# A change to a kernel

A Trainium2 kernel in Tile for eight cores. Each change is traced through the code before it is run; then its result is given, and at the end why.

## The inputs

From the reference program:

~~~python
kernel_name = 'mk_seq_preln_d1_jaxref_r8_8ba3ef'
~~~

The reference program's inputs, by name, type and shape, before any split over the cores:

~~~text
L0_attn_x: bfloat16 [4, 1024, 128]
L0_attn_Wq: bfloat16 [128, 128]
L0_attn_bq: bfloat16 [128]
L0_attn_Wk: bfloat16 [128, 128]
L0_attn_bk: bfloat16 [128]
L0_attn_Wv: bfloat16 [128, 128]
L0_attn_bv: bfloat16 [128]
L0_attn_Wo: bfloat16 [128, 128]
L0_attn_bo: bfloat16 [128]
L0_ffn_Wg: bfloat16 [128, 8]
L0_ffn_Ws1: bfloat16 [128, 256]
L0_ffn_Ws3: bfloat16 [128, 256]
L0_ffn_Ws2: bfloat16 [256, 128]
L0_ffn_We1: bfloat16 [8, 128, 256]
L0_ffn_We3: bfloat16 [8, 128, 256]
L0_ffn_We2: bfloat16 [8, 256, 128]
~~~

## The kernel

This version passes the check below.

~~~python
from contextlib import ExitStack
import ml_dtypes
import numpy as np
from concourse import bass, mybir
BF = mybir.dt.bfloat16
FH = mybir.dt.float16
F32 = mybir.dt.float32
ACT = mybir.ActivationFunctionType
ALU = mybir.AluOpType
ENG = mybir.EngineType
EPS = 1e-5
H, NS = 16, 4
MASKED = -60000.0
SCALE = 1.0 / float(np.sqrt(8.0))
def input_shard_spec():
    return {"L0_attn_x": (("core_a", "core_b"), None, None)}
def kernel(tc, ins, outs):
    nc = tc.nc
    out = outs[0]
    x = ins["L0_attn_x"]
    par = nc.gpsimd.partition_id() & 1
    par_pe = {}
    k = np.arange(128)[:, None]
    i = np.arange(64)[None, :]
    masks = np.stack([np.where(k <= 2 * i + p, 0.0, MASKED) for p in range(2)], 0).astype(np.float16)
    mask_d = nc.inline_tensor(masks, name="causal_masks")
    hm = np.zeros((128, H, 128), np.float16)
    for h in range(H):
        hm[8 * h : 8 * h + 8, h, :] = 1.0
    hm_d = nc.inline_tensor(hm, name="head_masks")
    eyes = np.stack([np.eye(128, dtype=ml_dtypes.bfloat16).view(np.float16), np.eye(128, dtype=np.float16)], 1)
    id_d = nc.inline_tensor(eyes, name="idents_bf_fh")
    sel = np.zeros((8, 8, 128), np.float16)
    for e in range(8):
        sel[e, e, :] = 1.0
    sel_d = nc.inline_tensor(sel, name="expert_sel")
    with ExitStack() as st:
        cp = st.enter_context(tc.sbuf_pool(name="const", bufs=1))
        wk = st.enter_context(tc.sbuf_pool(name="work", bufs=2))
        pp = st.enter_context(tc.sbuf_pool(name="probs", bufs=8))
        sm = st.enter_context(tc.sbuf_pool(name="small", bufs=4))
        psS = st.enter_context(tc.psum_pool(name="psS", bufs=2))
        psA = st.enter_context(tc.psum_pool(name="psA", bufs=1))
        tl = st.enter_context(tc.sbuf_pool(name="tail", bufs=8))
        x4 = st.enter_context(tc.sbuf_pool(name="x2", bufs=NS))
        psH = st.enter_context(tc.psum_pool(name="psH", bufs=2))
        x_sb = cp.tile([128, 8, 128], BF, name="x_sb")
        xv = x[0].rearrange("(s p) d -> p s d", p=128)
        idents = cp.tile([128, 2, 128], FH, name="idents")
        ident, idh = idents[:, 0, :].bitcast(BF), idents[:, 1, :]
        wraw = cp.tile([128, 4, 128], BF, name="wraw")
        bqk = cp.tile([128, 2], BF, name="bqk")
        hmask = cp.tile([128, H, 128], FH, name="hmask")
        bvo = cp.tile([128, 2, 128], BF, name="bvo")
        cmask = cp.tile([128, 64], FH, name="cmask")
        xq = cp.tile([128, NS, 128], BF, name="xq")
        wg = cp.tile([128, 8], BF, name="wg")
        esel = cp.tile([8, 8, 128], FH, name="esel")
        w1 = cp.tile([128, 9, 256], BF, name="w1")
        w3 = cp.tile([128, 9, 256], BF, name="w3")
        w2 = cp.tile([128, 9, 2, 128], BF, name="w2")
        def attn_in(nm):
            return ins["L0_attn_" + nm]
        def ffn_in(nm):
            return ins["L0_ffn_" + nm]
        nc.sync.dma_start(out=x_sb[:, 0:2, :], in_=xv[:, 0:2, :])
        nc.scalar.dma_start(out=idents[:], in_=id_d[:, :, :])
        nc.sync.dma_start(out=wraw[:, 0, :], in_=attn_in("Wq")[:, :])
        nc.scalar.dma_start(out=wraw[:, 1, :], in_=attn_in("Wk")[:, :])
        nc.sync.dma_start(out=hmask[:, 0:8, :], in_=hm_d[:, 0:8, :])
        nc.sync.dma_start(out=bqk[:, 0:1], in_=attn_in("bq")[:, None])
        nc.sync.dma_start(out=bqk[:, 1:2], in_=attn_in("bk")[:, None])
        nc.gpsimd.dma_start(out=cmask[:], in_=mask_d[bass.ds(par, 1), :, :].rearrange("o k i -> (o k) i"))
        nc.sync.dma_start(out=x_sb[:, 2:4, :], in_=xv[:, 2:4, :])
        nc.sync.dma_start(out=wraw[:, 2, :], in_=attn_in("Wv")[:, :])
        nc.sync.dma_start(out=bvo[:, 0, :], in_=attn_in("bv")[None, :].to_broadcast([128, 128]))
        nc.sync.dma_start(out=hmask[:, 8:16, :], in_=hm_d[:, 8:16, :])
        nc.sync.dma_start(out=x_sb[:, 4:8, :], in_=xv[:, 4:8, :])
        nc.sync.dma_start(out=wraw[:, 3, :], in_=attn_in("Wo")[:, :])
        nc.sync.dma_start(out=bvo[:, 1, :], in_=attn_in("bo")[None, :].to_broadcast([128, 128]))
        nc.gpsimd.dma_start(
            out=xq[:], in_=x[0].rearrange("(j p t) d -> p j t d", p=128, t=2)[:, :, bass.ds(par, 1), :].rearrange("p j t d -> p j (t d)")
        )
        nc.sync.dma_start(out=wg[:], in_=ffn_in("Wg")[:, :])
        nc.sync.dma_start(out=esel[:], in_=sel_d[:, :, :])
        nc.sync.dma_start(out=w1[:, 8, :], in_=ffn_in("Ws1")[:, :])
        nc.sync.dma_start(out=w3[:, 8, :], in_=ffn_in("Ws3")[:, :])
        nc.sync.dma_start(out=w2[:, 8], in_=ffn_in("Ws2").rearrange("(c f) d -> f c d", f=128))
        nc.sync.dma_start(out=w1[:, 0:8, :], in_=ffn_in("We1").rearrange("e d f -> d e f"))
        nc.sync.dma_start(out=w3[:, 0:8, :], in_=ffn_in("We3").rearrange("e d f -> d e f"))
        for c in range(2):
            nc.sync.dma_start(out=w2[:, 0:8, c, :], in_=ffn_in("We2").rearrange("e (c f) d -> c f e d", f=128)[c])
        nhalf = cp.tile([128, 8], F32, name="nhalf")
        vaug = cp.tile([128, 8, H, 9], BF, name="vaug")
        bqkf = cp.tile([128, 2], F32, name="bqkf")
        idf = cp.tile([128, 128], F32, name="idf")
        wT = cp.tile([128, 3, 128], BF, name="wT")
        woT = cp.tile([128, 128], F32, name="woT")
        epst = cp.tile([128, 1], F32, name="epst")
        xn = cp.tile([128, 8, 128], FH, name="xn")
        xT = cp.tile([128, 8, 128], FH, name="xT")
        kT = cp.tile([128, 8, 128], FH, name="kT")
        qm = [cp.tile([128, H, 128], FH, name=f"qm{j}") for j in range(NS)]
        mv = cp.tile([128, 8, 2], F32, name="mv")
        rstd = cp.tile([128, 8], F32, name="rstd")
        xb = cp.tile([128, NS, 128], F32, name="xb")
        osb = [cp.tile([128, 128], BF, name=f"osb{j}") for j in range(NS)]
        every = [cp.tile([128, 8, 128], BF, name=f"every{j}") for j in range(NS)]
        xTq = xT[:].rearrange("p s t -> p (s t)").rearrange("p (j i t) -> p j i t", j=NS, t=2)
        sched = tc.manual_schedule(engines={ENG.PE, ENG.Activation, ENG.DVE, ENG.Pool})
        st.enter_context(sched)
        qs = {}
        def bn(src, mvt):
            stt = sm.tile([128, 6], F32, name="bnst")
            nc.vector.bn_stats(stt[:], src)
            nc.vector.bn_aggr(mvt, stt[:])
        def p_stats(j):
            stt = sm.tile([128, 2, 6], F32, name="bnst2")
            for n in range(2):
                nc.vector.bn_stats(stt[:, n, :], x_sb[:, 2 * j + n, :])
            for n in range(2):
                nc.vector.bn_aggr(mv[:, 2 * j + n, :], stt[:, n, :])
        def p_rstd_pool(j):
            sl = slice(2 * j, 2 * j + 2)
            ve = sm.tile([128, 2], F32, name="ve")
            nc.vector.tensor_scalar_add(ve[:], mv[:, sl, 1], EPS)
            nc.gpsimd.tensor_tensor(rstd[:, sl], ve[:], nhalf[:, 0:2], ALU.pow)
        def p_xn(j, eng):
            for s in (2 * j, 2 * j + 1):
                eng.tensor_scalar(xn[:, s, :], x_sb[:, s, :], mv[:, s, 0:1], rstd[:, s : s + 1], ALU.subtract, ALU.mult)
        def p_xT_mm(j):
            pt = psH.tile([128, 2, 128], FH, tag="hg", name="pt")
            for s in (2 * j, 2 * j + 1):
                nc.tensor.transpose(pt[:, s - 2 * j, :], xn[:, s, :], idh)
            return pt
        def p_xT_cp(j, pt):
            nc.vector.tensor_copy(xT[:, 2 * j : 2 * j + 2, :], pt[:])
        def p_qk_mm(j):
            pk = psH.tile([128, 512], F32, tag="hg", name="pk")
            nc.tensor.matmul(pk[:, 0:128], wT[:, 0, :], xTq[:, j, :, bass.ds(par_pe[0], 1)], start=True, stop=True)
            nc.tensor.matmul(pk[:, 256:512], wT[:, 1, :], xT[:, 2 * j : 2 * j + 2, :], start=True, stop=True)
            return pk
        def p_qk_cp(j, pk):
            q = wk.tile([128, 128], FH, name="q")
            qs[j] = q
            nc.vector.tensor_scalar_add(q[:], pk[:, 0:128], bqkf[:, 0:1])
            kp = pk[:, 256:512].rearrange("p (s t) -> p s t", s=2)
            kt = kT[:, 2 * j : 2 * j + 2, :]
            if j < 2:
                nc.scalar.activation(kt, kp, ACT.Identity, bias=bqkf[:, 1:2])
            else:
                nc.vector.tensor_scalar_add(kt, kp, bqkf[:, 1:2])
        def p_qm(j, eng, h0, n):
            eng.tensor_tensor(qm[j][:, h0 : h0 + n, :], qs[j][:].unsqueeze(1).to_broadcast([128, n, 128]), hmask[:, h0 : h0 + n, :], ALU.mult)
        def p_v_mm(j):
            pv_ = psH.tile([128, 2, 128], F32, tag="hg", name="pvp")
            for s in (2 * j, 2 * j + 1):
                nc.tensor.matmul(pv_[:, s - 2 * j, :], xT[:, s, :], wT[:, 2, :], start=True, stop=True)
            return pv_
        def p_v_cp(j, pv_):
            for s in (2 * j, 2 * j + 1):
                nc.vector.tensor_tensor(
                    vaug[:, s, :, 0:8],
                    pv_[:, s - 2 * j, :].rearrange("p (h d) -> p h d", h=H),
                    bvo[:, 0, :].rearrange("p (h d) -> p h d", h=H),
                    ALU.add,
                )
        def p_wT_mm(n):
            pw = psH.tile([128, 128], BF, tag="hg", name="pw")
            nc.tensor.transpose(pw[:], wraw[:, n, :], ident)
            return pw
        def p_wT_cp(n, pw):
            nc.vector.tensor_copy(woT[:] if n == 3 else wT[:, n, :], pw[:])
        units = []
        for j in range(NS):
            order = [2 * j, 2 * j + 1] + list(range(2 * j))
            for kb in order:
                if kb == 2 * j + 1:
                    units.append((j, kb, list(range(16)), 64))
                else:
                    units.append((j, kb, list(range(8)), 0))
                    units.append((j, kb, list(range(8, 16)), 0))
        n_u = len(units)
        s_tiles, p_tiles, pv_t = {}, {}, {}
        last_of = {j: max(u for u in range(n_u) if units[u][0] == j) for j in range(NS)}
        pv_left = {j: sum(len(un[2]) for un in units if un[0] == j) for j in range(NS)}
        pv_first = {j: True for j in range(NS)}
        def e_qk(u):
            j, kb, heads, c0 = units[u]
            n = len(heads)
            s = psS.tile([128, 1024], F32, tag="S", name="S")
            s_tiles[u] = s
            for g in range(2):
                hs = heads[g * n // 2 : (g + 1) * n // 2]
                m = kb >= 2 * j
                nc.tensor.matmul(
                    s[:, 512 * g : 512 * (g + 1)], kT[:, kb, :], qm[j][:, hs[0] : hs[-1] + 1, c0:128], start=True, stop=not m
                )
                if m:
                    sv = s[:, 512 * g : 512 * (g + 1)].rearrange("p (h q) -> p h q", h=n // 2)[:, :, 0:64]
                    nc.tensor.matmul(sv, idh, cmask[:].unsqueeze(1).to_broadcast([128, n // 2, 64]), start=False, stop=True)
        def e_exp(u):
            j, kb, heads, c0 = units[u]
            n, w = len(heads), 128 - c0
            p = pp.tile([128, n, w], BF, tag="P", name="P")
            p_tiles[u] = p
            nc.scalar.activation(p[:], s_tiles.pop(u)[:].rearrange("p (h q) -> p h q", h=n), ACT.Exp, scale=SCALE)
        def e_pv(u):
            j, kb, heads, c0 = units[u]
            if j not in pv_t:
                pv_t[j] = psA.tile([128, H, 9], F32, tag="pv", name="pv")
            p = p_tiles.pop(u)
            for a, h in enumerate(heads):
                pv_left[j] -= 1
                nc.tensor.matmul(
                    pv_t[j][c0:128, h, :], p[:, a, :], vaug[:, kb, h, :], start=pv_first[j], stop=pv_left[j] == 0, skip_group_check=True
                )
                pv_first[j] = False
        x1s, x2Ts, ys = {}, {}, {}
        def misc(shape, dt, name):
            return psA.tile(shape, dt, tag="misc", name=name)
        attn = {}
        def normalise(j):
            pv = pv_t[j]
            rl = sm.tile([128, H], F32, name="rl")
            a = wk.tile([128, H, 8], F32, name="a")
            attn[j] = a
            return [
                lambda: nc.vector.reciprocal(rl[:], pv[:, :, 8]),
                lambda: nc.vector.tensor_tensor(a[:], pv[:, :, 0:8], rl[:].unsqueeze(2).to_broadcast([128, H, 8]), ALU.mult),
            ]
        def g_post(j):
            a = attn[j]
            aT = wk.tile([128, 128], F32, name="aT")
            pt = []
            def tr_a():
                pt.append(misc([128, 128], F32, "pat"))
                nc.tensor.transpose(pt[0][:], a[:].rearrange("p h d -> p (h d)"), idf[:])
            yield [tr_a, lambda: nc.vector.tensor_copy(aT[:], pt[0][:])]
            po = misc([128, 128], F32, "po")
            nc.tensor.matmul(po[:], aT[:], woT[:], start=True, stop=True)
            yield None
            x1 = tl.tile([128, 128], F32, tag="x1", name="x1")
            x1s[j] = x1
            mv2 = sm.tile([128, 2], F32, name="mv2")
            stt = sm.tile([128, 6], F32, name="bnst")
            ve = sm.tile([128, 1], F32, name="ve2")
            yield [
                lambda: nc.vector.tensor_tensor(x1[:], po[:], xb[:, j, :], ALU.add),
                lambda: nc.vector.bn_stats(stt[:], x1[:]),
                lambda: nc.vector.bn_aggr(mv2[:], stt[:]),
                lambda: nc.vector.tensor_scalar_add(ve[:], mv2[:, 1:2], EPS),
            ]
            r2 = sm.tile([128, 1], F32, name="r2")
            nc.gpsimd.tensor_tensor(r2[:], ve[:], nhalf[:, 0:1], ALU.pow)
            yield None
            xn2 = wk.tile([128, 128], FH, name="xn2")
            x2T = x4.tile([128, 9, 128], FH, tag="x2T", name="x2T")
            x2Ts[j] = x2T
            pt2 = []
            def tr_x():
                pt2.append(misc([128, 128], FH, "pt2"))
                nc.tensor.transpose(pt2[0][:], xn2[:], idh)
            yield [
                lambda: nc.vector.tensor_scalar(xn2[:], x1[:], mv2[:, 0:1], r2[:], ALU.subtract, ALU.mult),
                tr_x,
                lambda: nc.vector.tensor_copy(x2T[:, 8, :], pt2[0][:]),
            ]
            pg = misc([128, 8], F32, "pg")
            pgs[j] = pg
            nc.tensor.matmul(pg[:], x2T[:, 8, :], wg[:], start=True, stop=True)
            yield None
        pgs, ths = {}, {}
        def e_gate(j):
            ths[j] = sm.tile([128, 8], F32, name="th")
            nc.scalar.activation(ths[j][:], pgs.pop(j)[:], ACT.Tanh, scale=0.5)
        def topk(th, dt):
            g = sm.tile([128, 8], F32, name="g")
            m8 = sm.tile([128, 8], F32, name="m8")
            den = sm.tile([128, 1], F32, name="den")
            rest = sm.tile([128, 8], F32, name="rest")
            rden = sm.tile([128, 1], F32, name="rden")
            seln = sm.tile([128, 8], F32, name="seln")
            wgt = sm.tile([128, 8], dt, name="wgt")
            return wgt, [
                lambda: nc.vector.tensor_scalar(g[:], th[:], 0.5, 0.5, ALU.mult, ALU.add),
                lambda: nc.vector.max(m8[:], g[:]),
                lambda: nc.vector.memset(m8[:, 2:8], -1.0),
                lambda: nc.vector.tensor_tensor(den[:], m8[:, 0:1], m8[:, 1:2], ALU.add),
                lambda: nc.vector.match_replace(rest[:], m8[:], g[:], 0.0),
                lambda: nc.vector.reciprocal(rden[:], den[:]),
                lambda: nc.vector.tensor_tensor(seln[:], g[:], rest[:], ALU.subtract),
                lambda: nc.vector.tensor_scalar(wgt[:], seln[:], rden[:], None, ALU.mult),
            ]
        def g_route(j):
            wgt, ops = topk(ths[j], FH)
            yield ops[:4]
            yield None
            yield ops[4:]
            pwt = misc([8, 128], FH, "pwt")
            nc.tensor.transpose(pwt[:], wgt[:], idh)
            yield None
            wgT = sm.tile([8, 128], FH, name="wgT")
            yield [lambda: nc.vector.tensor_copy(wgT[:], pwt[:])]
            x2T = x2Ts[j]
            for c in range(2):
                pb = misc([128, 4, 128], F32, "pb")
                for e in range(4):
                    nc.tensor.matmul(pb[:, e, :], esel[:, 4 * c + e, :], wgT[:], start=True, stop=True)
                yield None
                yield [
                    lambda pb=pb, c=c: nc.vector.tensor_tensor(
                        x2T[:, 4 * c : 4 * c + 4, :], pb[:], x2T[:, 8, :].unsqueeze(1).to_broadcast([128, 4, 128]), ALU.mult
                    )
                ]
            yield None
        def mm_h(o, j, e):
            for f in range(2):
                nc.tensor.matmul(o[:, f, :], w1[:, e, 128 * f : 128 * f + 128], x2Ts[j][:, 8, :], start=True, stop=True)
        def mm_g(o, j, e):
            for f in range(2):
                nc.tensor.matmul(o[:, f, :], w3[:, e, 128 * f : 128 * f + 128], x2Ts[j][:, e, :], start=True, stop=True)
        def mm_y(j, b, e, first, last):
            for f in range(2):
                nc.tensor.matmul(ys[j][:], b[:, f, :], w2[:, e, f, :], start=first and f == 0, stop=last and f == 1)
        prods = {}
        def wide_h(s, j, es):
            for n, e in enumerate(es):
                mm_h(s[:, n], j, e)
        def wide_g(s, j, es):
            for n, e in enumerate(es):
                mm_g(s[:, n], j, e)
        def wide_silu(h, es):
            a = tl.tile([128, len(es), 2, 128], BF, tag="tsilu", name="tsilu")
            nc.scalar.activation(a[:], h[:, 0 : len(es)], ACT.Silu)
            return a
        def wide_prod(a, g, j, es, k):
            b = tl.tile([128, len(es), 2, 128], BF, tag="tprod", name="tprod")
            nc.vector.scalar_tensor_tensor(b[:], a[:], k, g[:, 0 : len(es)], ALU.mult, ALU.mult)
            for n, e in enumerate(es):
                prods[j, e] = b[:, n]
        JOBS = ((8,), (0, 1), (2, 3), (4, 5), (6, 7))
        def phase2():
            jobs = [(j, es) for j in range(NS) for es in JOBS]
            post = g_post(NS - 1)
            route = None
            def post_dve():
                nonlocal route
                if pgs:
                    e_gate(NS - 1)
                    route = g_route(NS - 1)
                for op in next(route or post, None) or ():
                    op()
            def post_pe():
                next(route or post, None)
            def e_y(j, es):
                if es == JOBS[0]:
                    ys[j] = psA.tile([128, 128], F32, tag="misc" if j == 2 else "pv", name="y")
                for e in es:
                    mm_y(j, prods[j, e], e, e == 8, e == 7)
                if es == JOBS[-1]:
                    nc.vector.scalar_tensor_tensor(osb[j][:], ys[j][:], 1.0 / 3.0, x1s[j][:], ALU.mult, ALU.add)
                    send(j)
            for op in normalise(NS - 1):
                op()
            for n, (j, es) in enumerate(jobs):
                if n % 3 < 2:
                    s = psS.tile([128, 2, 2, 2, 128], F32, tag="S", name="hgw")
                    h, g = s[:, 0], s[:, 1]
                else:
                    h, g = [psH.tile([128, 2, 2, 128], F32, tag="hg", name="hgw2")[:] for _ in range(2)]
                wide_h(h, j, es)
                wide_g(g, j, es)
                a = wide_silu(h, es)
                if n >= 2:
                    e_y(*jobs[n - 2])
                post_dve()
                post_pe()
                wide_prod(a, g, j, es, 1.0)
            for n in (2, 1):
                e_y(*jobs[-n])
        ov = out.rearrange("b (j p t) d -> j p b t d", j=NS, t=2)
        def send(j):
            inc = cc.remote_dma_broadcast_einops(every[j][:], osb[j][:], remote_sem=cc.sems[j], repeat="R p f -> S p R f")
            cc.wait_inc(cc.sems[j], inc, acquire=[every[j][:]])
            nc.sync.dma_start(out=ov[j], in_=every[j][:].rearrange("p (b t) d -> p b t d", t=2))
        cc = st.enter_context(tc.collective(replica_groups=[list(range(8))], shared_outs=[e[:] for e in every], sems=NS))
        warm = cp.tile([128, 512], FH, name="warm")
        nc.vector.memset(warm[:], 0.0)
        nc.vector.memset(epst[:], EPS)
        nc.gpsimd.memset(nhalf[:], -0.5)
        nc.gpsimd.memset(vaug[:, :, :, 8:9], 1.0)
        nc.gpsimd.tensor_copy(idf[:], ident)
        wps = psA.tile([128, 512], F32, tag="misc", name="wps")
        def warm_up(n, w=512):
            for _ in range(n):
                nc.tensor.matmul(wps[:, 0:w], warm[:, 0:128], warm[:, 0:w], start=True, stop=True)
        warm_up(4)
        par_pe[0] = nc.tensor.partition_id() & 1
        warm_up(1)
        p_stats(0)
        sd = sm.tile([128, 2], F32, name="sd")
        nc.scalar.activation(sd[:], mv[:, 0:2, 1], ACT.Sqrt, bias=epst[:])
        nc.vector.reciprocal(rstd[:, 0:2], sd[:])
        pw = psH.tile([128, 2, 128], BF, tag="hg", name="pwqk")
        for n in range(2):
            nc.tensor.transpose(pw[:, n, :], wraw[:, n, :], ident)
            warm_up(3, 128)
        nc.scalar.copy(wT[:, 0:2, :], pw[:])
        nc.scalar.preload_act_table(ACT.Exp)
        p_xn(0, nc.vector)
        pt = p_xT_mm(0)
        warm_up(4, 128)
        p_xT_cp(0, pt)
        p_stats(1)
        p_rstd_pool(1)
        nc.vector.tensor_copy(bqkf[:], bqk[:])
        pk = p_qk_mm(0)
        warm_up(4)
        p_qk_cp(0, pk)
        p_qm(0, nc.vector, 0, 4)
        p_qm(0, nc.vector, 4, 4)
        e_qk(0)
        p_xn(1, nc.vector)
        pt = p_xT_mm(1)
        p_qm(0, nc.vector, 8, 8)
        e_qk(1)
        p_xT_cp(1, pt)
        pk = p_qk_mm(1)
        e_exp(0)
        e_exp(1)
        p_qk_cp(1, pk)
        e_qk(2)
        pw = p_wT_mm(2)
        p_qm(1, nc.vector, 0, 4)
        p_qm(1, nc.vector, 4, 4)
        p_wT_cp(2, pw)
        def g_prologue():
            yield [lambda: p_stats(2), lambda: p_rstd_pool(2)]
            pvp0 = p_v_mm(0)
            yield None
            yield [lambda: p_v_cp(0, pvp0), lambda: p_qm(1, nc.vector, 8, 8)]
            pw = p_wT_mm(3)
            yield None
            nc.gpsimd.tensor_tensor(xb[:], xq[:], bvo[:, 1, :].unsqueeze(1).to_broadcast([128, NS, 128]), ALU.add)
            yield [lambda: p_xn(2, nc.vector), lambda: p_wT_cp(3, pw)]
            pvp1 = p_v_mm(1)
            pt2 = p_xT_mm(2)
            yield None
            yield [lambda: p_xT_cp(2, pt2), lambda: p_v_cp(1, pvp1)]
            pk2 = p_qk_mm(2)
            yield None
            yield [lambda: p_qk_cp(2, pk2), lambda: p_stats(3), lambda: p_rstd_pool(3)]
            pvp2 = p_v_mm(2)
            yield None
            p_qm(2, nc.gpsimd, 0, 4)
            yield [lambda: p_v_cp(2, pvp2)]
            yield None
            p_qm(2, nc.gpsimd, 4, 4)
            yield [lambda: p_xn(3, nc.vector)]
            yield None
            p_qm(2, nc.gpsimd, 8, 4)
            yield []
            pt3 = p_xT_mm(3)
            yield None
            p_qm(2, nc.gpsimd, 12, 4)
            yield [lambda: p_xT_cp(3, pt3)]
            yield None
            yield []
            pk3 = p_qk_mm(3)
            yield None
            yield [lambda: p_qk_cp(3, pk3)]
            yield None
            p_qm(3, nc.gpsimd, 0, 4)
            yield []
            pvp3 = p_v_mm(3)
            yield None
            yield [lambda: p_v_cp(3, pvp3)]
            for g in range(4, H, 4):
                p_qm(3, nc.gpsimd, g, 4)
                yield None
                yield []
            yield None
        def g_slot_post(j):
            yield from g_post(j)
            yield from g_route(j)
        def resume(queue):
            while queue:
                r = next(queue[0], "end")
                if r != "end":
                    return r
                queue.pop(0)
            return None
        def weave(streams):
            streams = [list(x) for x in streams if x]
            while streams:
                for x in streams:
                    x.pop(0)()
                streams = [x for x in streams if x]
        pros, posts = [g_prologue()], []
        pend_pv, phase, fin = [], "dve", []
        for u in range(n_u):
            if u > 1:
                e_exp(u)
            for j in list(pgs):
                e_gate(j)
            if 3 <= u + 1 < n_u:
                e_qk(u + 1)
            fresh = any(w >= 0 and units[w][0] != units[u][0] for w in (u - 1, u - 2))
            pend_pv.append((u + (3 if fresh else 2 if u < 8 else 1), u))
            streams = [normalise(j) for j in fin]
            posts.extend(g_slot_post(j) for j in fin)
            fin = []
            for dl, v in sorted(pend_pv):
                if dl <= u:
                    e_pv(v)
                    pend_pv.remove((dl, v))
                    if pv_left[units[v][0]] == 0 and units[v][0] < NS - 1:
                        fin.append(units[v][0])
            if phase == "dve" and posts:
                streams.append(resume(posts))
                phase = "pe" if posts else "dve"
            streams = [[f for x in streams if x for f in x], resume(pros)]
            weave(streams)
            if phase == "pe":
                resume(posts)
                phase = "dve"
            resume(pros)
        nc.scalar.preload_act_table_set("silu_and_others")
        for dl, v in sorted(pend_pv):
            e_pv(v)
        assert not posts
        phase2()
~~~

## The check

Each version is built for the chip and then run in the instruction-level simulator with its race detector on. The run must end, and the outputs must be finite and agree with the reference within bounds. A version can fail by a data race, a semaphore race, a deadlock, NaN or inf, wrong values, a read of memory that it has not written, or a refusal by the build. The simulator fills memory that was never written with NaN and refuses most reads of bytes that still belong to an earlier tile. Tile gives a tile its slot at its first write; tiles of one tag take their slots in the order in which the code first writes them, while other ready work may be reordered; a deadlock over slots is found when the kernel is built.

## Change 1, to the kernel above

~~~diff
--- before.py
+++ after.py
@@ -231,12 +231,12 @@
             ]
         def g_post(j):
             a = attn[j]
+            yield []
+            pt = misc([128, 128], F32, "pat")
+            nc.tensor.transpose(pt[:], a[:].rearrange("p h d -> p (h d)"), idf[:])
+            yield None
             aT = wk.tile([128, 128], F32, name="aT")
-            pt = []
-            def tr_a():
-                pt.append(misc([128, 128], F32, "pat"))
-                nc.tensor.transpose(pt[0][:], a[:].rearrange("p h d -> p (h d)"), idf[:])
-            yield [tr_a, lambda: nc.vector.tensor_copy(aT[:], pt[0][:])]
+            yield [lambda: nc.vector.tensor_copy(aT[:], pt[:])]
             po = misc([128, 128], F32, "po")
             nc.tensor.matmul(po[:], aT[:], woT[:], start=True, stop=True)
             yield None
@@ -257,15 +257,11 @@
             xn2 = wk.tile([128, 128], FH, name="xn2")
             x2T = x4.tile([128, 9, 128], FH, tag="x2T", name="x2T")
             x2Ts[j] = x2T
-            pt2 = []
-            def tr_x():
-                pt2.append(misc([128, 128], FH, "pt2"))
-                nc.tensor.transpose(pt2[0][:], xn2[:], idh)
-            yield [
-                lambda: nc.vector.tensor_scalar(xn2[:], x1[:], mv2[:, 0:1], r2[:], ALU.subtract, ALU.mult),
-                tr_x,
-                lambda: nc.vector.tensor_copy(x2T[:, 8, :], pt2[0][:]),
-            ]
+            yield [lambda: nc.vector.tensor_scalar(xn2[:], x1[:], mv2[:, 0:1], r2[:], ALU.subtract, ALU.mult)]
+            pt2 = misc([128, 128], FH, "pt2")
+            nc.tensor.transpose(pt2[:], xn2[:], idh)
+            yield None
+            yield [lambda: nc.vector.tensor_copy(x2T[:, 8, :], pt2[:])]
             pg = misc([128, 8], F32, "pg")
             pgs[j] = pg
             nc.tensor.matmul(pg[:], x2T[:, 8, :], wg[:], start=True, stop=True)
@@ -293,6 +289,8 @@
                 lambda: nc.vector.tensor_scalar(wgt[:], seln[:], rden[:], None, ALU.mult),
             ]
         def g_route(j):
+            yield []
+            yield None
             wgt, ops = topk(ths[j], FH)
             yield ops[:4]
             yield None
@@ -342,20 +340,10 @@
         JOBS = ((8,), (0, 1), (2, 3), (4, 5), (6, 7))
         def phase2():
             jobs = [(j, es) for j in range(NS) for es in JOBS]
-            post = g_post(NS - 1)
-            route = None
-            def post_dve():
-                nonlocal route
-                if pgs:
-                    e_gate(NS - 1)
-                    route = g_route(NS - 1)
-                for op in next(route or post, None) or ():
-                    op()
-            def post_pe():
-                next(route or post, None)
+            posts.append(g_slot_post(NS - 1))
             def e_y(j, es):
                 if es == JOBS[0]:
-                    ys[j] = psA.tile([128, 128], F32, tag="misc" if j == 2 else "pv", name="y")
+                    ys[j] = psA.tile([128, 128], F32, tag="pv", name="y")
                 for e in es:
                     mm_y(j, prods[j, e], e, e == 8, e == 7)
                 if es == JOBS[-1]:
@@ -363,20 +351,32 @@
                     send(j)
             for op in normalise(NS - 1):
                 op()
+            prev = None
             for n, (j, es) in enumerate(jobs):
                 if n % 3 < 2:
                     s = psS.tile([128, 2, 2, 2, 128], F32, tag="S", name="hgw")
                     h, g = s[:, 0], s[:, 1]
                 else:
                     h, g = [psH.tile([128, 2, 2, 128], F32, tag="hg", name="hgw2")[:] for _ in range(2)]
+                if state["posts"] == "pe" and posts:
+                    resume(posts)
+                    state["posts"] = "dve"
+                for i in list(pgs):
+                    e_gate(i)
                 wide_h(h, j, es)
                 wide_g(g, j, es)
                 a = wide_silu(h, es)
                 if n >= 2:
                     e_y(*jobs[n - 2])
-                post_dve()
-                post_pe()
-                wide_prod(a, g, j, es, 1.0)
+                if posts:
+                    for op in resume(posts) or ():
+                        op()
+                    state["posts"] = "pe"
+                if prev:
+                    wide_prod(*prev)
+                prev = (a, g, j, es, 1.0)
+            assert not posts
+            wide_prod(*prev)
             for n in (2, 1):
                 e_y(*jobs[-n])
         ov = out.rearrange("b (j p t) d -> j p b t d", j=NS, t=2)
@@ -435,44 +435,40 @@
         p_qm(1, nc.vector, 0, 4)
         p_qm(1, nc.vector, 4, 4)
         p_wT_cp(2, pw)
+        pvp = p_v_mm(0)
+        p_qm(1, nc.vector, 8, 8)
+        p_stats(2)
+        p_rstd_pool(2)
+        p_v_cp(0, pvp)
+        p_xn(2, nc.vector)
         def g_prologue():
-            yield [lambda: p_stats(2), lambda: p_rstd_pool(2)]
-            pvp0 = p_v_mm(0)
-            yield None
-            yield [lambda: p_v_cp(0, pvp0), lambda: p_qm(1, nc.vector, 8, 8)]
+            yield []
+            pt2 = p_xT_mm(2)
             pw = p_wT_mm(3)
             yield None
             nc.gpsimd.tensor_tensor(xb[:], xq[:], bvo[:, 1, :].unsqueeze(1).to_broadcast([128, NS, 128]), ALU.add)
-            yield [lambda: p_xn(2, nc.vector), lambda: p_wT_cp(3, pw)]
+            yield [lambda: p_xT_cp(2, pt2), lambda: p_wT_cp(3, pw)]
+            pk2 = p_qk_mm(2)
             pvp1 = p_v_mm(1)
-            pt2 = p_xT_mm(2)
-            yield None
-            yield [lambda: p_xT_cp(2, pt2), lambda: p_v_cp(1, pvp1)]
-            pk2 = p_qk_mm(2)
-            yield None
-            yield [lambda: p_qk_cp(2, pk2), lambda: p_stats(3), lambda: p_rstd_pool(3)]
+            yield None
+            yield [lambda: p_qk_cp(2, pk2), lambda: p_v_cp(1, pvp1)]
+            p_qm(2, nc.gpsimd, 0, 4)
+            p_qm(2, nc.gpsimd, 4, 4)
             pvp2 = p_v_mm(2)
             yield None
-            p_qm(2, nc.gpsimd, 0, 4)
-            yield [lambda: p_v_cp(2, pvp2)]
-            yield None
-            p_qm(2, nc.gpsimd, 4, 4)
+            yield [lambda: p_v_cp(2, pvp2), lambda: p_stats(3)]
+            p_qm(2, nc.gpsimd, 8, 4)
+            p_qm(2, nc.gpsimd, 12, 4)
+            p_rstd_pool(3)
+            yield None
             yield [lambda: p_xn(3, nc.vector)]
-            yield None
-            p_qm(2, nc.gpsimd, 8, 4)
-            yield []
             pt3 = p_xT_mm(3)
             yield None
-            p_qm(2, nc.gpsimd, 12, 4)
             yield [lambda: p_xT_cp(3, pt3)]
-            yield None
-            yield []
             pk3 = p_qk_mm(3)
             yield None
             yield [lambda: p_qk_cp(3, pk3)]
-            yield None
             p_qm(3, nc.gpsimd, 0, 4)
-            yield []
             pvp3 = p_v_mm(3)
             yield None
             yield [lambda: p_v_cp(3, pvp3)]
@@ -498,36 +494,44 @@
                     x.pop(0)()
                 streams = [x for x in streams if x]
         pros, posts = [g_prologue()], []
-        pend_pv, phase, fin = [], "dve", []
+        pend_pv, fin = [], []
+        state = {"pros": "dve", "posts": "dve"}
+        def pe_phase(name, queue):
+            if state[name] == "pe" and queue:
+                resume(queue)
+                state[name] = "dve"
+                return []
+            if queue:
+                r = resume(queue)
+                if queue:
+                    state[name] = "pe"
+                return r or []
+            return []
         for u in range(n_u):
+            for j in list(pgs):
+                e_gate(j)
             if u > 1:
                 e_exp(u)
-            for j in list(pgs):
-                e_gate(j)
             if 3 <= u + 1 < n_u:
                 e_qk(u + 1)
-            fresh = any(w >= 0 and units[w][0] != units[u][0] for w in (u - 1, u - 2))
-            pend_pv.append((u + (3 if fresh else 2 if u < 8 else 1), u))
             streams = [normalise(j) for j in fin]
             posts.extend(g_slot_post(j) for j in fin)
             fin = []
+            post_ops = pe_phase("posts", posts)
+            if state["posts"] == "dve" and posts:
+                post_ops = pe_phase("posts", posts)
+            weave([pe_phase("pros", pros)])
+            weave([[f for x in streams for f in x]])
+            weave([post_ops])
+            fresh = any(w >= 0 and units[w][0] != units[u][0] for w in (u - 1, u - 2))
+            pend_pv.append((u + (3 if fresh else 2 if u < 8 else 1), u))
             for dl, v in sorted(pend_pv):
                 if dl <= u:
                     e_pv(v)
                     pend_pv.remove((dl, v))
                     if pv_left[units[v][0]] == 0 and units[v][0] < NS - 1:
                         fin.append(units[v][0])
-            if phase == "dve" and posts:
-                streams.append(resume(posts))
-                phase = "pe" if posts else "dve"
-            streams = [[f for x in streams if x for f in x], resume(pros)]
-            weave(streams)
-            if phase == "pe":
-                resume(posts)
-                phase = "dve"
-            resume(pros)
         nc.scalar.preload_act_table_set("silu_and_others")
         for dl, v in sorted(pend_pv):
             e_pv(v)
-        assert not posts
         phase2()
~~~

### Trace

Step 1. Hunks in order.
- `g_post` head: the `pat` transpose (tag misc) becomes its own PE stage behind an empty `yield []`, and `aT` is created afterwards.
- `g_post` tail: the `xn2`, `pt2` transpose and `x2T[:, 8]` copy are split over stages.
- `g_route`: one empty pair is put in front.
- `phase2`: the queue `posts` replaces `post`/`route`. All `y` tiles take tag pv, and `wide_prod` is deferred by one job.
- Before the loop: `p_v_mm(0)`, `p_qm(1, 8, 8)`, `p_stats(2)`, `p_rstd_pool(2)`, `p_v_cp(0)` and `p_xn(2)` are hoisted, and `g_prologue` is regrouped.
- Main loop: `pe_phase` and `state` arrive, e_gate goes before e_exp, normalise and post work go before e_pv, and `assert not posts` moves.

Step 2. Stage count of `g_slot_post`, as pairs D (list) and P (None). D1 empty/P1 pat; D2 aT/P2 po; D3 x1/P3 r2; D4 xn2/P4 pt2; D5 x2T/P5 pg; D6 empty/P6; D7 ops[:4]/P7; D8 ops[4:]/P8 pwt; D9 wgT/P9 pb0; D10/P10 pb1; D11/P11. That is 11 strictly alternating pairs, so `state["posts"]` cannot slip out of parity. When a generator ends, `resume` pops it inside a D call, and the next one starts with `yield []`.

Step 3. Units per j are 3, 7, 11 and 15, so n_u = 36: j=0 has u 0-2, j=1 3-9, j=2 10-20, j=3 21-35. Deadlines: unit 2 at 4, unit 3 at 6, unit 9 at 10, unit 10 at 13, unit 20 at 21, unit 21 at 24. So fin is filled at u=4, 10 and 21, and normalise runs at u=5, 11 and 22. The next pv tile is first written at 6, 13 and 24. Tag pv has one slot, and each reader is emitted before the next writer.

Step 4. Does a post stage read `a` before normalise writes it? At u=5, `post_ops = pe_phase("posts", posts)` runs before the normalise weave, but D1 is empty and `attn[0]` was set when `normalise(0)` was called. The transpose comes at u=6. Post 0 spans 5-16, post 1 has D1 at u=16 and P11 at u=27, and post 2 has D1 at u=27, long after its normalise at u=22. Tile `a` has 2 slots: a2 (u=22) reuses a0, read at u=6; a3 reuses a1, read at u=17. Both are free in time.

Step 5. `pe_phase("pros", pros)` is called once per iteration, so the prologue moves at half the old rate. Is anything late?
- u=0 empty; 1 transposes for xT(2) and wT(3); 2 their copies and `xb`; 3 pk2, pvp1; 4 `p_qk_cp(2)`, `p_v_cp(1)`; 5 qm2 heads 0-7, pvp2; 6 v_cp(2), stats(3); 7 qm2 heads 8-15, rstd(3); 8 xn(3); 9 pt3; 10 xT_cp(3); 11 pk3; 12 qk_cp(3); 13 qm3 0-3, pvp3; 14 v_cp(3); 15, 17 and 19 the other three quarters of qm3.
- Readers: `e_qk(10)` is emitted at u=9 and needs qm2 0-7 (u=5) and kT 4 (u=4). `e_qk(11)` at u=10 needs heads 8-15 (u=7). `e_qk(21)` at u=20 needs qm3 0-7 (13, 15), and `e_qk(22)` at u=21 needs 8-15 (17, 19). `e_qk(4)` at u=3 reads qm1 8-15, written before the loop.
- vaug: unit 3 is consumed at u=6 after v_cp(1) at 4; unit 10 at 13 after 6; unit 21 at 24 after 14. woT and xb exist from u=2, while P2 of post 0 is at u=7.
The slower pace still meets every reader, the tightest by one iteration (qm3 quarter at 19 against e_qk at 21 leaves two; v_cp(1) leaves two).

Step 6. Tag hg, 2 slots, write order: pk1, pw(2), pvp0, pt2, pw3, pk2, pvp1, pvp2, pt3, pk3, pvp3. Each has the reader of the tile two before it emitted ahead of it. pvp0 has `p_qk_cp(1)`, pt2 has `p_wT_cp(2)`, pw3 has `p_v_cp(0)`, pk2 and pvp1 (u=3) have the copies of u=2, and pvp2 (u=5) has qk_cp(2) of u=4. No cycle forms on the in-order queues. `p_v_mm(0)` reads wT[2], whose copy is the preceding line.

Step 7. `p_rstd_pool(3)` is called directly at u=7; `p_stats(3)` was woven at u=6, so mv is written. `p_xn(2)` before the loop follows `p_stats(2)` and the Pool pow. Tile q has 2 slots: q2 (u=4) replaces q0 and q3 (u=12) replaces q1, and their qm readers are already issued.

Step 8. Tag misc, one slot: pat is read at D2 before po at P2; po at D3 before pt2 at P4; pt2 at D5 before pg at P5. pg is read by e_gate at the head of the next iteration, before pwt at P8. `topk(ths[j])` is D7, in the iteration where e_gate has just run; the added empty pair makes that so. pwt at D9 precedes pb0 at P9, and pb0 at D10 precedes pb1. Every slot release is emitted first.

Step 9. Main loop end: u=35 does P8 and D9 of post 2 and leaves state "pe". phase2: n=0 P9, D10; n=1 P10, D11; n=2 P11, then D1 of post 3, after normalise(3). Post 3 has Pk at n=2+k: pg at 7, gate at 8, D5 at 6, D10 at 11, D11 at 12, P11 at 13, where the D call pops it. `assert not posts` after n=19 holds. Job (2,(0,1)) at n=11 needs x2T[2] from n=0; job (3,(8,)) at n=15 and (3,(0,1)) at n=16 come after 6 and 11.

Step 10. Deferred product: prod(n-1) is emitted in iteration n, after `e_y(*jobs[n - 2])`. That e_y reads prods of n-2, emitted in iteration n-1. S slots: n=3 reuses n=0's, prod(0) emitted in n=1; n=4 reuses n=1's, prod(1) in n=2; n=5's hg pair reuses n=2's, prod(2) in n=3. The last `wide_prod(*prev)` precedes e_y of jobs 18 and 19.

Step 11. y on tag pv: y0 is first written at n=2 after normalise(3); the osb read of y0 is emitted at n=6 and y1 starts at n=7, likewise 12, 17 and the tail. Only one y group is open in that bank, so its start flag clears no other sum; the Trainium skill's PSUM page says such a clear covers the whole bank for the written quadrants. Post 3's Pool pow is at n=5, ahead of `send(0)` at n=6. The internals of `cc` are not printed, but its calls keep their order.

Step 12. Names: `state`, `posts`, `resume` and `g_slot_post` are bound in `kernel` before phase2 is called, and phase2 rebinds none of them. No shapes, pools or operand dtypes change.

Step 13. No fault was found. The riskiest access is e_qk's read of `qm[3]` under the halved prologue, closed by the qm3 calls falling at u=13 to 19 before the `e_qk(u + 1)` of u=20 and 21. Next is the leftover of post 2, closed by phase2's `state["posts"] == "pe"` branch. The forecast is a pass.

Verdict before the run: it passes the check (chance of passing: 92 in 100).

### Result

The version passed the check.

## Why change 1 passed

A near version read memory that it had not written, or went out of bounds:

~~~text
concourse.bass_interp.WorkerFailure: Worker process crashed during simulation: 1 (exit code 1), 2 (exit code 1), 3 (exit code 1), 4 (exit code 1), 5 (exit code 1), 6 (exit code 1), 7 (exit code 1), 8 (exit code 1)
Worker 1 raised RuntimeError: Attempt to read data for sbuf tensor qm2_173 (id: 31) accessed memory that's uninitialized
(The other workers' errors are in this exception's `raised`, and on stderr.)
~~~

From that version to this one:

~~~diff
--- before.py
+++ after.py
@@ -454,15 +454,15 @@
             yield [lambda: p_qk_cp(2, pk2), lambda: p_v_cp(1, pvp1)]
             p_qm(2, nc.gpsimd, 0, 4)
+            p_qm(2, nc.gpsimd, 4, 4)
             pvp2 = p_v_mm(2)
             yield None
-            p_qm(2, nc.gpsimd, 4, 4)
             yield [lambda: p_v_cp(2, pvp2), lambda: p_stats(3)]
+            p_qm(2, nc.gpsimd, 8, 4)
+            p_qm(2, nc.gpsimd, 12, 4)
             p_rstd_pool(3)
             yield None
-            p_qm(2, nc.gpsimd, 8, 4)
             yield [lambda: p_xn(3, nc.vector)]
             pt3 = p_xT_mm(3)
             yield None
-            p_qm(2, nc.gpsimd, 12, 4)
             yield [lambda: p_xT_cp(3, pt3)]
             pk3 = p_qk_mm(3)
~~~

The place most easily broken is the order in which `qm[2]` is written and read. `pe_phase("pros", pros)` now resumes the prologue once per iteration, and it runs after `e_qk(u + 1)` in the same iteration. Unit 11 (j=2, block 4, heads 8-15) is therefore read at u=10, before that iteration's prologue step.

In this version `p_qm(2, nc.gpsimd, 8, 4)` and `p_qm(2, nc.gpsimd, 12, 4)` both stand ahead of `p_rstd_pool(3)` and are emitted at u=7, three iterations before the read.

In the near version `p_qm(2, nc.gpsimd, 8, 4)` ran at u=8. `p_qm(2, nc.gpsimd, 12, 4)` stood after the pt3 stage's `yield None`, so it ran at u=10, after `e_qk(11)` had been emitted. Heads 12-15 were read before anything wrote them. The message names only the tensor, `qm2_173`, as uninitialized. By the emission order the pair is the matmul of `e_qk(11)` that reads heads 12-15 and that multiply: it is the only read of `qm[2]` emitted before its write, and the lines that differ move only writes of `qm[2]`.

The deciding rule comes from the code's trace order and the checker: a read emitted before its write has no write to depend on, and never-written bytes read by a matmul like this one are refused.

The other halved-rate inputs also arrive early: heads 12-15 of `qm[3]` at u=19 for a read at u=21, and `p_v_cp(1, pvp1)` at u=4 for a read at u=6.

On a chip. No chip run of this version is shown, and a pass in the simulator leaves that open.

The trace in hindsight. The forecast was right. Step 5 decided it: it placed "qm2 heads 8-15" at u=7 against `e_qk(11)` at u=10, the very read that failed in the near version.

Step 5 is false in "the tightest by one iteration": among the readers it lists, which stand outside the prologue, the smallest margins are two, 19 against 21 and 4 against 6. Step 9 is false in "pg at 7, gate at 8": `phase2` calls `e_gate(i)` right after `resume(posts)`, so the gate is also at n=7. Step 8's "at the head of the next iteration" is true in the main loop but false in `phase2` for the same reason; D7 at n=8 still follows.

Step 11 left the unprinted internals of `cc` open; the pass settles that for the simulator only.

To carry over. When a generator woven into a loop is resumed less often, assign each of its writes an iteration number and compare it with the iteration that emits the first read. Count a write in the same iteration as late if the read is emitted ahead of the resume call.
